# A change to a kernel

A Trainium2 kernel in raw Bass. Each change is traced through the code before it is run; then its result is given, and at the end why.

## The inputs

The reference program's inputs, by name, type and shape:

~~~text
x: float32 [8, 512, 256]
ctx_768: float32 [8, 1024, 192]
L0_xattn_w_q: float32 [256, 1024]
L0_xattn_w_kv: float32 [192, 2048]
L0_xattn_w_out: float32 [1024, 256]
L0_xattn_b_out: float32 [256]
L0_ffn_Wr: float32 [256, 8]
L0_ffn_br: float32 [8]
L0_ffn_W1: float32 [8, 256, 256]
L0_ffn_b1: float32 [8, 256]
L0_ffn_W2: float32 [8, 256, 256]
L0_ffn_b2: float32 [8, 256]
L1_xattn_q_w: float32 [256, 256]
L1_xattn_q_b: float32 [256]
L1_xattn_k_w: float32 [256, 192]
L1_xattn_k_b: float32 [256]
L1_xattn_v_w: float32 [256, 192]
L1_xattn_v_b: float32 [256]
L1_xattn_o_w: float32 [256, 256]
L1_xattn_o_b: float32 [256]
L1_ffn_W_in: float32 [256, 1024]
L1_ffn_b_in: float32 [1024]
L1_ffn_W_out: float32 [1024, 256]
L1_ffn_b_out: float32 [256]
~~~

## The kernel

This version passes the check below. Parts that the changes do not touch are left out, as marked.

~~~python
from contextlib import ExitStack
import concourse.bass as bass
from concourse import mybir
F32 = mybir.dt.float32
F32R = mybir.dt.float32r
I32 = mybir.dt.int32
U32 = mybir.dt.uint32
ALU = mybir.AluOpType
ACT = mybir.ActivationFunctionType
AX = mybir.AxisListType
P = 128
B, NQ, D = 8, 512, 256
# ... lines 13 to 19 left out
NP = H0 // 2
# ... lines 21 to 28 left out
JQ = D // HD1
# ... lines 30 to 42 left out
def pair(b, p):
    return Pair(b, p, p // 2, p % 2)
def pair_in_loop(b, h, u):
    return Pair(b, 2 * h + 1 + u, h + (u + 1) // 2, (1 + u) % 2)
def row_statistics(nc, dve, xb, stats, mv, veps, s_ln, before):
    for qt in range(QT):
        nc.vector.bn_stats(stats[:, qt, :], xb[qt]).then_inc(s_ln, 1)
    dve.wait_ge(s_ln, before + 4)
# ... lines 51 to 53 left out
    dve.wait_ge(s_ln, before + 9)
# ... lines 55 to 63 left out
def first_attention(nc, ident, ones, mhalf, d, wk_parts, ctx_parts, x_next):
    with ExitStack() as ctx:
# ... lines 66 to 69 left out
        def sem(name):
            return ctx.enter_context(nc.semaphore("a0_" + name))
# ... lines 72 to 92 left out
        q_hl = sb("q_hl", [P, 2, 2, NQ], F32R)
        q_hm = sb("q_hm", [P, 2, 2, NQ], F32R)
        prob = sb("prob", [P, RING, 2, NQ])
        prob_sum = sb("prob_sum", [P, 2, NQ])
        o_raw = sb("o_raw", [P, NQ])
        recip = sb("recip", [P, NQ])
        oT = sb("oT", [P, NP, NQ])
        kh_n = sb("kh_n", [P, NK], F32R)
        kl_n = sb("kl_n", [P, NK], F32R)
        ql_n = sb("ql_n", [P, NQ], F32R)
        qz = sb("qz", [P, 2, NQ], F32R)
        mhalves = sb("mhalves", [P, QT, 2, 2])
        mcol = sb("mcol", [P, 2, QT, 2])
        ps_t = [psum(f"t{i}", [P, 2, NQ]) for i in range(2)]
        ps_m = psum("m", [P, 2, 512])
        ps_o = psum("o", [P, NQ])
        ps_x = psum("x", [P, NQ])
        out_banks = [ps_o[:], ps_x[:], ps_m[:, 0, :], ps_m[:, 1, :]]
        s_first = sem("ident_and_first_x")
        s_raw = sem("raw_weights")
        s_wh = sem("weights_high")
        s_wl = sem("weights_low")
        s_ws = sem("wk_parts_stored")
        s_ch = sem("ctx_high")
        s_cl = sem("ctx_low")
        s_cs = sem("ctx_parts_stored")
        s_xin = sem("x_in")
        s_xres = sem("x_res")
        s_xs = sem("x_stored")
        s_const = sem("const")
        s_ctx = sem("ctx_loaded")
        s_w = [sem("w_loaded0"), sem("w_loaded1")]
        s_vp = [sem("v_pair0"), sem("v_pair1")]
        s_ln = sem("ln_steps")
        s_rstd = sem("rstd")
        s_bias = sem("bias_added")
        s_tr = sem("transposed")
        s_xnT = sem("xnT_ready")
        s_vps = sem("v_projected")
        s_va = sem("v_kept_by_act")
        s_vd = sem("v_kept_by_dve")
        s_kq = sem("kq_projected")
        s_hi = sem("kq_split_hi")
        s_lo = sem("kq_split_lo")
        s_stk = sem("kq_stacked")
        s_zero = sem("zero_fills")
        s_mx = sem("max_scores")
        s_max = sem("max_taken")
        s_mcol = sem("max_of_halves")
        s_mrow = sem("max_rows")
        s_mkept = sem("max_rows_kept")
        s_qk = sem("scores")
        s_exp = sem("exp_done")
        s_pv = sem("pv_done")
        s_acc = sem("sums_added")
# ... lines 148 to 153 stand in the diff
        s_x = sem("x_updated")
        ctx_weights = ((ctx_high[:], 0, P), (ctx_low[:], 0, P), (ctx_high[:], 1, P),
                       (ctx_tail[:], 2, P), (ctx_tail[:], 3, P))
        ZEROS = 3
        STACKS = 16 * 12
        raw_v = oT[:, 0:4, :].rearrange("p (c a) n -> p c (a n)", c=2)
        raw_k = oT[:, 4:8, :].rearrange("p (c a) n -> p c (a n)", c=2)
        pieces_k = k_hh[:].rearrange("p u h k -> p (u h) k")
        def split_tasks():
            for raw, out in ((raw_v, wv), (raw_k, pieces_k)):
                yield raw[:, 0, :], out[:, 0, :], None, out[:, 1, :]
                yield raw[0:DC1, 1, :], out[0:DC1, 2, :], out[DC1:P, 2, :], out[0:DC1, 3, :]
        block = ctx.enter_context(nc.Block())
        @block.sync
        def _(sp):
            x_view = d["x"].rearrange("(t p) f -> p t f", p=P)
            x_out = x_next.rearrange("(t p) f -> p t f", p=P)
            sp.dma_start(x_res[:], x_view[:, 0:QT, :]).then_inc(s_first, 16)
            sp.dma_start(ident[:], d["ident"]).then_inc(s_first, 16)
            def load_w(pr, col):
                u = pr.set
                sp.dma_start(wq[:, u], d["wq"][bass.ds(col, 1)].rearrange("a (c k) n -> k (a c) n", k=P)
                             ).then_inc(s_w[u], 16)
                sp.dma_start(wk[:, u, :, :].bitcast(F32),
                             wk_parts[bass.ds(col, 1), :, :, :].rearrange("a p c n -> p (a c) n")
                             ).then_inc(s_w[u], 16)
            def load_weights(nx):
                sp.wait_ge(s_kq, 3 * nx.g - 3)
                load_w(nx, nx.p)
            def load_values(nx):
                sp.wait_ge(s_pv, KT * nx.g)
                sp.dma_start(v_pair[:, nx.set], v_all[:, :, bass.ds(nx.p * P, P)]).then_inc(s_vp[nx.set], 16)
            def stack(nx):
                u = nx.set
                heads = (slice(0, HD0), slice(HD0, P))
                def move(dst, src):
                    sp.dma_start(dst.bitcast(F32), src.bitcast(F32)).then_inc(s_stk, 16)
                sp.wait_ge(s_hi, 3 * nx.g + 1)
                for hd in range(2):
                    move(k_hh[heads[0], u, hd, :], kh_n[heads[hd], :])
                    move(k_hh[heads[1], u, hd, :], kh_n[heads[hd], :])
                sp.wait_ge(s_hi, 3 * nx.g + 3)
                for hd in range(2):
                    move(q_hl[heads[0], u, hd, :], qz[heads[hd], hd, :])
                    move(q_hm[heads[0], u, hd, :], qz[heads[hd], hd, :])
                sp.wait_ge(s_lo, 3 * nx.g + 1)
                for hd in range(2):
                    move(k_lm[heads[0], u, hd, :], kl_n[heads[hd], :])
                sp.wait_ge(s_lo, 3 * nx.g + 3)
                for hd in range(2):
                    move(q_hl[heads[1], u, hd, :], ql_n[heads[hd], :])
            def load_context(b):
                sp.dma_start(ctx_raw[:, 0, :], d["ctxT"][bass.ds(b, 1), 0:P, :].rearrange("a k n -> k (a n)")
                             ).then_inc(s_ctx, 16)
                sp.dma_start(ctx_raw[0:DC1, 1, :],
# ... lines 209 to 213 left out
            def batch(b, first, last):
                if not last:
# ... lines 216 to 224 left out
                load_weights(pair(b, 1))
                load_values(pair(b, 1))
# ... lines 227 to 230 left out
                if not last:
                    sp.wait_ge(s_ln, 14 * (b + 2))
                    load_context(b + 1)
                load_weights(pair(b, 2))
                stack(pair(b, 1))
                load_values(pair(b, 2))
                with sp.Fori(0, NP // 2 - 2) as h:
                    for v in range(2):
                        load_weights(pair_in_loop(b, h, v + 2))
                        stack(pair_in_loop(b, h, v + 1))
                        load_values(pair_in_loop(b, h, v + 2))
                load_weights(pair(b, NP - 1))
                stack(pair(b, NP - 2))
                load_values(pair(b, NP - 1))
                if not last:
                    sp.wait_ge(s_kq, 3 * (NP * (b + 1) - 1))
                    load_w(pair(b + 1, 0), 0)
                stack(pair(b, NP - 1))
                if not last:
                    stack(pair(b + 1, 0))
            load_context(0)
            sp.dma_start(raw_v[:, 0, :], d["wv"][0:P, :]).then_inc(s_raw, 16)
            sp.dma_start(raw_v[0:DC1, 1, :], d["wv"][P:DC, :]).then_inc(s_raw, 16)
            sp.dma_start(raw_k[:, 0, :].rearrange("p (a n) -> p a n", a=NP),
                         d["wk"][:, 0:P, :].rearrange("a k n -> k a n")).then_inc(s_raw, 16)
            sp.dma_start(raw_k[0:DC1, 1, :].rearrange("p (a n) -> p a n", a=NP),
                         d["wk"][:, P:DC, :].rearrange("a k n -> k a n")).then_inc(s_raw, 16)
            sp.dma_start(bout[:], d["bout"]).then_inc(s_const, 16)
            sp.dma_start(wout[:], d["wout"].rearrange("(h p) f -> p h f", p=P)).then_inc(s_const, 16)
            sp.wait_ge(s_wh, 6)
            sp.wait_ge(s_wl, 4)
            sp.wait_ge(s_zero, ZEROS)
            for c in range(4):
                sp.dma_start(wk_parts[:, :, c, :].rearrange("a p n -> p a n"),
                             pieces_k[:, c, :].bitcast(F32).rearrange("p (a n) -> p a n", a=NP)
                             ).then_inc(s_ws, 16)
            sp.wait_ge(s_ws, 64)
            load_w(pair(0, 0), 0)
            stack(pair(0, 0))
            batch(0, True, False)
            with sp.Fori(1, B - 1) as b:
                batch(b, False, False)
            batch(B - 1, False, True)
            store(B - 1)
            sp.wait_ge(s_xs, 16 * B)
            sp.wait_ge(s_cs, 48 * B)
        @block.tensor
        def _(pe):
            def turn_queries(b):
                pe.wait_ge(s_ln, 14 * (b + 1))
                for c in range(DCH):
                    for qt in range(QT):
                        mm = pe.transpose(ps_m[:, c, qt * P:(qt + 1) * P], xn[:, qt, c * P:(c + 1) * P],
                                          ident[:])
                mm.then_inc(s_tr, 1)
            def project_k(pr):
                pe.wait_ge(s_w[pr.set], 32 * pr.loads)
                u = pr.set
                for n in range(2):
                    keys = slice(n * 512, (n + 1) * 512)
                    for context, piece, rows in ctx_weights:
                        mm = pe.matmul(ps_m[:, n, :], wk[0:rows, u, piece, :], context[:, keys],
                                       start=(piece == 0 and context is ctx_weights[0][0]), stop=(piece == 3))
                    mm.then_inc(s_kq, 1)
# ... lines 295 to 301 stand in the diff
                hd, qt, n = c // (MS // 2), c // 2 % QT, c % 2
                if c == 0:
                    pe.wait_ge(s_lo, 3 * pr.g + 1)
                    pe.wait_ge(s_hi, 3 * pr.g + 3)
                elif c >= 2:
                    pe.wait_ge(s_max, MS * pr.g + c - 1)
                pe.matmul(ps_m[:, n, :], qz[:, hd, qt * P:(qt + 1) * P],
                          kh_n[:, n * 512:(n + 1) * 512], start=True, stop=True).then_inc(s_mx, 1)
            def max_rows(pr):
                pe.wait_ge(s_mcol, pr.g + 1)
                pe.wait_ge(s_lo, 3 * pr.g + 3)
                for qt in range(QT):
                    mm = pe.matmul(ps_x[HD0:HD0 + 2, qt * P:(qt + 1) * P], mcol[:, pr.set, qt, :],
                                   ident[:], start=True, stop=True)
                mm.then_inc(s_mrow, 1)
            def scores(pr, t, among=None):
                u = pr.set
                keys = slice(t * P, (t + 1) * P)
                if t == 0:
                    pe.wait_ge(s_stk, STACKS * (pr.g + 1))
                if t >= 2:
                    pe.wait_ge(s_exp, KT * pr.g + t - 1)
                for hd in range(2):
                    pe.matmul(ps_t[t % 2][:, hd, :], k_hh[:, u, hd, keys], q_hl[:, u, hd, :],
                              start=True, stop=False)
                if among is not None:
                    max_scores(*among)
                for hd in range(2):
                    if t == 0:
                        pe.wait_ge(s_mkept, 2 * pr.g + 1 + hd)
                    mm = pe.matmul(ps_t[t % 2][:, hd, :], k_lm[0:HD0 + 2, u, hd, keys],
                                   q_hm[0:HD0 + 2, u, hd, :], start=False, stop=True)
                mm.then_inc(s_qk, 1)
            def probs_v(pr, t):
                pe.wait_ge(s_exp, KT * pr.g + t + 1)
                for hd in range(2):
                    mm = pe.matmul(ps_o[hd * HD0:(hd + 1) * HD0, :],
                                   v_pair[:, pr.set, t, hd * HD0:(hd + 1) * HD0], prob[:, t % RING, hd, :],
                                   start=(t == 0), stop=(t == KT - 1))
                mm.then_inc(s_pv, 1)
            def denominators(pr):
                pe.wait_ge(s_acc, (KT - 1) * (pr.g + 2))
                for hd in range(2):
                    mm = pe.matmul(ps_x[hd * HD0:(hd + 1) * HD0, :], ones[:, 0:HD0],
                                   prob_sum[:, hd, :], start=True, stop=True)
                mm.then_inc(s_den, 1)
            def attend(pr, before, nx, turned=None):
                todo = [(nx, c) for c in range(MS)] if nx is not None else []
                def maxima(count):
                    for _ in range(min(count, len(todo))):
                        max_scores(*todo.pop(0))
                def among():
                    return todo.pop(0) if todo else None
                scores(pr, 0)
# ... lines 356 to 386 stand in the diff
                probs_v(pr, KT - 2)
                probs_v(pr, KT - 1)
            def project_v(b, t):
                if t >= 2:
                    pe.wait_ge(s_va if t % 2 == 0 else s_vd, KT // 2 * b + t // 2)
                for n in range(2):
                    cols = slice(n * 512, (n + 1) * 512)
                    for context, piece, rows in ctx_weights:
                        mm = pe.matmul(ps_t[t % 2][:, n, :], context[:, t * P:(t + 1) * P], wv[0:rows, piece, cols],
                                       start=(piece == 0 and context is ctx_weights[0][0]), stop=(piece == 3))
                mm.then_inc(s_vps, 1)
            def project_out(b):
                pe.wait_ge(s_ot, NP * (b + 1))
                for qt in range(QT):
                    for hp in range(NP):
                        mm = pe.matmul(out_banks[qt][:, 0:D], oT[:, hp, qt * P:(qt + 1) * P],
                                       wout[:, hp, :], start=(hp == 0), stop=(hp == NP - 1))
                    mm.then_inc(s_out, 1)
                pe.wait_ge(s_x, QT * (b + 1))
            def batch(b, last):
                pe.wait_ge(s_va, KT // 2 * (b + 1))
                pe.wait_ge(s_vd, KT // 2 * (b + 1))
                attend(pair(b, 0), None, pair(b, 1))
                with pe.Fori(0, NP // 2 - 1) as h:
                    for u in range(2):
# ... lines 412 to 418 stand in the diff
                    for t in range(KT):
                        if t == 2:
                            pe.wait_ge(s_mkept, 2 * NP * (b + 1) + 2)
                            denominators(pair(b, NP - 1))
                        project_v(b + 1, t)
                project_out(b)
            pe.sem_inc(s_pv, KT)
            pe.sem_inc(s_den, 2)
            pe.wait_ge(s_first, 32)
            turn_queries(0)
            pe.wait_ge(s_xnT, 1)
            pe.wait_ge(s_cl, 2)
            pe.wait_ge(s_wl, 2)
            first = pair(0, 0)
            for t in range(KT):
                project_v(0, t)
                if t == KT // 2 - 1:
                    project_k(first)
                    project_q(first, None)
                for c in FIRST_MAXIMA.get(t, []):
                    max_scores(first, c)
            max_rows(first)
            pe.wait_ge(s_const, 32)
            pe.wait_ge(s_sel, 4)
            with pe.Fori(0, B - 1) as b:
                batch(b, False)
            batch(B - 1, True)
        @block.scalar
        def _(act):
            def exps(pr, t):
                act.wait_ge(s_qk, KT * pr.g + t + 1)
                act.wait_ge(s_pv, KT * (pr.g + 1) + t - RING + 1)
                act.wait_ge(s_acc, (KT - 1) * (pr.g + 1) + (max(t - RING, 1) if t >= RING else t - RING + 1))
                nc.scalar.activation(prob[:, t % RING], ps_t[t % 2][:, :, :], ACT.Exp,
                                     scale=SCALE0).then_inc(s_exp, 1)
            def split_high_k(nx):
                act.wait_ge(s_kq, 3 * nx.g + 2)
                nc.scalar.copy(kh_n[:], ps_m[:].rearrange("p a n -> p (a n)")).then_inc(s_hi, 1)
            def split_high_q(nx):
                act.wait_ge(s_kq, 3 * nx.g + 3)
                for hd in range(2):
                    rows = slice(hd * HD0, (hd + 1) * HD0)
                    nc.scalar.copy(qz[rows, hd, :], ps_x[rows, :]).then_inc(s_hi, 1)
            def keep_max_rows(nx):
                act.wait_ge(s_mrow, nx.g + 1)
                for hd in range(2):
                    nc.scalar.copy(q_hm[HD0:HD0 + 2, nx.set, hd, :], ps_x[HD0:HD0 + 2, :]).then_inc(s_mkept, 1)
            def keep_o(pr):
# ... lines 467 to 472 stand in the diff
                    out, whole = ctx_high[:], ctx_raw[:, 0, :]
# ... lines 474 to 494 stand in the diff
                keep_o(pr)
            def keep_turned(b):
                act.wait_ge(s_tr, b + 1)
                nc.scalar.copy(xnT[:], ps_m[:]).then_inc(s_xnT, 1)
            def keep_v(b, t):
# ... lines 500 to 519 stand in the diff
                    nc.scalar.mul(k_lm[HD0:HD0 + 2, u, hd, :],
                                  ident[HD0:HD0 + 2, HD0 + hd:HD0 + hd + 1].to_broadcast([2, NK]), -1.0
                                  ).then_inc(s_sel, 1)
            for c in range(2):
                split_context_high(0, c)
            act.wait_ge(s_raw, 64)
            for whole, high, second, _low in split_tasks():
                nc.scalar.copy(high, whole).then_inc(s_wh, 1)
                if second is not None:
                    nc.scalar.copy(second, whole).then_inc(s_wh, 1)
            keep_turned(0)
            keep_v(0, 0)
            keep_v(0, 2)
            act.wait_ge(s_ws, 64)
            first = pair(0, 0)
            act.wait_ge(s_zero, ZEROS)
            split_high_k(first)
            split_high_q(first)
            keep_v(0, 4)
            keep_v(0, 6)
            keep_max_rows(first)
            with act.Fori(0, B - 1) as b:
                batch(b, False)
            batch(B - 1, True)
        @block.vector
        def _(dve):
            rows = [x_in[:, qt, :] for qt in range(QT)]
            first_rows = [x_res[:, qt, :] for qt in range(QT)]
            def split_context_low(b, c):
                dve.wait_ge(s_ch, 2 * b + c + 1)
                if c == 0:
                    low, whole, high = ctx_low[:], ctx_raw[:, 0, :], ctx_high[:]
                else:
                    low, whole, high = ctx_tail[DC1:P, :], ctx_raw[0:DC1, 1, :], ctx_tail[0:DC1, :]
                nc.vector.tensor_tensor(low, whole, high, ALU.subtract).then_inc(s_cl, 1)
            def split_low(nx):
                dve.wait_ge(s_hi, 3 * nx.g + 1)
                nc.vector.tensor_tensor(kl_n[:], ps_m[:].rearrange("p a n -> p (a n)"), kh_n[:],
                                        ALU.subtract).then_inc(s_lo, 1)
                for hd in range(2):
                    dve.wait_ge(s_hi, 3 * nx.g + 2 + hd)
                    rows = slice(hd * HD0, (hd + 1) * HD0)
                    nc.vector.tensor_tensor(ql_n[rows, :], ps_x[rows, :], qz[rows, hd, :],
                                            ALU.subtract).then_inc(s_lo, 1)
            def take_max(nx, c):
                dve.wait_ge(s_mx, MS * nx.g + c + 1)
                hd, qt, n = c // (MS // 2), c // 2 % QT, c % 2
                nc.vector.tensor_reduce(mhalves[:, qt, hd, n:n + 1], ps_m[:, n, :],
                                        AX.X, ALU.max).then_inc(s_max, 1)
            def join_max(nx):
# ... lines 570 to 578 stand in the diff
                nc.vector.tensor_tensor(oT[:, pr.p, :] if isinstance(pr.p, int) else
                                        oT[:, bass.ds(pr.p, 1), :].rearrange("p a n -> p (a n)"),
                                        o_raw[:], recip[:], ALU.mult).then_inc(s_ot, 1)
            def attend(before, nx, split=None):
                if before is not None:
                    invert(before)
                    normalise(before)
                if nx is not None:
                    split_low(nx)
                    for c in range(MS):
                        if split is not None and c == MS // 2:
                            split_context_low(split, 0)
                        take_max(nx, c)
                    join_max(nx)
                    if split is not None:
                        split_context_low(split, 1)
            def keep_v(b, t):
                dve.wait_ge(s_vps, KT * b + t + 1)
                nc.vector.tensor_copy(v_all[:, t, :], ps_t[1][:].rearrange("p a n -> p (a n)")
                                      ).then_inc(s_vd, 1)
            def batch(b, last):
                if not last:
                    dve.wait_ge(s_tr, b + 1)
                    dve.wait_ge(s_xin, 16 * (b + 1))
                    normalise_rows(nc, dve, rows, stats, mv, veps, rstd, xn, s_ln, s_rstd,
                                   b + 1, b + 2)
                attend(None, pair(b, 1))
                with dve.Fori(0, NP // 2 - 2) as h:
                    attend(pair_in_loop(b, h, -1), pair_in_loop(b, h, 1))
                    attend(pair_in_loop(b, h, 0), pair_in_loop(b, h, 2))
                attend(pair(b, NP - 4), pair(b, NP - 2))
                attend(pair(b, NP - 3), pair(b, NP - 1), split=None if last else b + 1)
                attend(pair(b, NP - 2), None if last else pair(b + 1, 0))
                if not last:
                    dve.wait_ge(s_vp[0], 16 * (NP // 2) * (b + 1))
                    dve.wait_ge(s_vp[1], 16 * (NP // 2) * (b + 1))
                    keep_v(b + 1, 1)
                invert(pair(b, NP - 1))
                normalise(pair(b, NP - 1))
                if not last:
                    for t in range(3, KT, 2):
                        keep_v(b + 1, t)
                dve.wait_ge(s_bias, b + 1)
                for qt in range(QT):
                    dve.wait_ge(s_out, QT * b + qt + 1)
                    nc.vector.tensor_tensor(x_res[:, qt, :], out_banks[qt][:, 0:D], x_res[:, qt, :], ALU.add
                                            ).then_inc(s_x, 1)
            dve.wait_ge(s_first, 32)
            normalise_rows(nc, dve, first_rows, stats, mv, veps, rstd, xn, s_ln, s_rstd, 0, 1)
            for c in range(2):
                split_context_low(0, c)
            for n, (whole, high, _second, low) in enumerate(split_tasks()):
                dve.wait_ge(s_wh, n // 2 * 3 + n % 2 + 1)
                nc.vector.tensor_tensor(low, whole, high, ALU.subtract).then_inc(s_wl, 1)
            first = pair(0, 0)
# ... lines 634 to 645 left out
        def _(pool):
# ... lines 647 to 657 left out
            def add_probs(g):
                acc = prob_sum[:]
                for t in range(1, KT):
                    pool.wait_ge(s_exp, KT * g + t + 1)
                    if t == 1:
                        pool.wait_ge(s_den, g + 2)
# ... lines 664 to 667 left out
            def batch(b, last):
                if not last:
# ... lines 670 to 681 left out
def experts(nc, x_sb, ident, mhalf, d, x_before):
    with ExitStack() as ctx:
# ... lines 684 to 687 left out
        def sem(name):
            return ctx.enter_context(nc.semaphore("e_" + name))
# ... lines 690 to 765 left out
        def _(pe):
# ... lines 767 to 782 left out
            def two_batches(i, last):
                for u in range(2):
# ... lines 785 to 796 left out
                    if not (last and u):
# ... lines 798 to 812 left out
        def _(act):
            def keep_turned(b):
                act.wait_ge(s_tr, b + 1)
                nc.scalar.copy(xnT[:, :, bass.ds(b * NQ, NQ)], ps_tr[:]).then_inc(s_xnT, 1)
            def two_batches(i, last):
                for u in range(2):
# ... lines 819 to 826 left out
                    if not (last and u):
# ... lines 828 to 872 left out
        def _(pool):
# ... lines 874 to 878 left out
            def two_batches(i, last):
                for u in range(2):
                    b = 2 * i + u
                    if not (last and u):
# ... lines 883 to 898 left out
def second_attention(nc, x_sb, ident, mhalf, d, ctx_parts, x_dram, spare, s_win, s_xs):
    with ExitStack() as ctx:
# ... lines 901 to 904 left out
        def sem(name):
            return ctx.enter_context(nc.semaphore("a1_" + name))
# ... lines 907 to 934 left out
        recip = sb("recip", [P, JQ])
# ... lines 936 to 942 left out
        ps_x = psum("x", [P, NQ])
        out_banks = [ps_o[:], ps_x[:], ps_m[:, 0, :], ps_m[:, 1, :]]
# ... lines 945 to 968 left out
        s_qk = sem("scores")
# ... lines 970 to 972 left out
        s_rec = sem("recip_done")
        s_on = sem("o_normalised")
        s_otr = sem("o_transposed")
        s_ot = sem("oT_ready")
# ... lines 977 to 1057 left out
        def _(pe):
            def turn_queries(b, c):
                pe.wait_ge(s_ln, 14 * (b + 1))
                for qt in range(QT):
                    mm = pe.transpose(ps_x[:, qt * P:(qt + 1) * P], xn[:, qt, c * P:(c + 1) * P], ident[:])
                mm.then_inc(s_tr, 1)
            def project(G, n, c, between=None):
                if c > 0:
                    pe.wait_ge(s_lo, 3 * G + c)
                if c < 2:
                    keys = slice(c * 512, (c + 1) * 512)
                    for step, (context, piece, rows) in enumerate(ctx_weights):
                        mm = pe.matmul(ps_x[:], wvp[0:rows, piece, n, :], context[:, keys],
# ... lines 1071 to 1074 left out
                else:
                    pe.matmul(ps_x[:], wqp[:, 0, n, :], xnT[:, 0, :], start=True, stop=False)
                    if between:
                        between(1)
                    pe.matmul(ps_x[:], wqp[:, 1, n, :], xnT[:, 1, :], start=False, stop=True).then_inc(s_kq, 1)
# ... lines 1080 to 1088 left out
            def max_rows(G, u):
                pe.wait_ge(s_mc, G + 1)
                for qt in range(QT):
                    mm = pe.matmul(ps_x[3 * QD:3 * QD + GH, qt * P:(qt + 1) * P], mcol[:, u, qt, :], ident[:],
                                   start=True, stop=True)
                mm.then_inc(s_mrow, 1)
            def scores(G, u, t, j):
                keys = slice(t * P, (t + 1) * P)
                if t > 0:
                    pe.wait_ge(s_exp, 2 * KT * G + 2 * t + j - 1)
                else:
                    pe.wait_ge(s_mkept, 2 * G + 1 + j)
                for h in range(2):
                    mm = pe.matmul(ps_t[j][:, h, :], vs[:, u, 2 * j + h, keys], qs[:, u, 2 * j + h, :],
                                   start=True, stop=True)
                mm.then_inc(s_qk, 1)
            def probs_v(G, n, t):
                pe.wait_ge(s_exp, 2 * KT * G + 2 * t + 2)
                for h in range(GH):
                    mm = pe.matmul(ps_o[QD * h:QD * (h + 1), :], v_all[:, t, GH * n + h, :],
                                   prob[:, t % RB, h, :], start=(t == 0), stop=(t == KT - 1))
                mm.then_inc(s_pv, 1)
            def attend(b, n, left):
                G, u = NG * b + n, n % 2
                todo = list(range(CMB)) if n < NG - 1 or left else []
                def maxima(count):
                    for _ in range(min(count, len(todo))):
                        max_scores(G + 1, (n + 1) % 2, todo.pop(0))
                ahead = n < NG - 2 or left
                maxima(2)
                pe.wait_ge(s_st[u], STACK * (2 * b + n // 2 + 1))
                for t in range(KT):
                    odd = t in (1, 3, 5)
                    if odd:
                        maxima(1)
                    scores(G, u, t, 0)
                    maxima(1)
                    scores(G, u, t, 1)
                    if t < KT - 1:
                        maxima(1)
                    if t == 1:
                        pe.wait_ge(s_oraw, G)
                    if t >= 1:
                        probs_v(G, n, t - 1)
                        if t < KT - 1:
                            maxima(1)
                    if ahead and n == 2 and t in (0, 2):
                        if t == 2:
                            pe.wait_ge(s_lo, 3 * (G + 2) + 1)
                        turn_queries(b + 1, t // 2)
                    if odd:
                        if ahead:
                            if n == 2 and t < 5:
                                pe.wait_ge(s_xnT, DCH * (b + 1) + t // 2 + 1)
                                pe.wait_ge(s_ctx, 48 * (b + 2))
                            project(G + 2, (n + 2) % NG, t // 2, maxima)
                        else:
                            maxima(1)
                        maxima(1)
                assert not todo
                if n < NG - 1 or left:
                    if ahead:
                        pe.wait_ge(s_lo, 3 * (G + 3))
                    max_rows(G + 1, (n + 1) % 2)
                probs_v(G, n, KT - 1)
# ... lines 1154 to 1167 left out
            def batch(b, left):
                pe.wait_ge(s_vk, KT * (b + 1))
                for n in range(NG):
                    attend(b, n, left)
# ... lines 1172 to 1179 left out
                pe.wait_ge(s_ot, b + 1)
# ... lines 1181 to 1213 left out
        def _(act):
# ... lines 1215 to 1219 left out
            def split_high(G, n, c):
# ... lines 1221 to 1223 left out
                nc.scalar.activation(out, ps_x[:], ACT.Identity,
                                     bias=(bvp if c < 2 else bqp)[:, n:n + 1]).then_inc(s_hi, 1)
            def keep_turned(b, c):
                act.wait_ge(s_tr, DCH * b + c + 1)
                nc.scalar.copy(xnT[:, c, :].rearrange("p (j r) -> p r j", j=JQ),
                               ps_x[:].rearrange("p (r j) -> p r j", j=JQ)).then_inc(s_xnT, 1)
            def keep_max_rows(G, u):
                act.wait_ge(s_mrow, G + 1)
                for j in range(2):
                    nc.scalar.copy(qs[3 * QD:3 * QD + GH, u, 2 * j:2 * j + 2, :],
                                   ps_x[3 * QD:3 * QD + GH, :].unsqueeze(1).to_broadcast([GH, 2, NQ])
                                   ).then_inc(s_mkept, 1)
            def attend(b, n, left):
                G, u = NG * b + n, n % 2
                ahead = n < NG - 2 or left
                if ahead:
                    act.wait_ge(s_st[u], STACK * (2 * b + n // 2 + 1))
                for t in range(KT):
                    exps(G, t, 0)
                    exps(G, t, 1)
                    if ahead and n == 2 and t in (0, 2):
                        keep_turned(b + 1, t // 2)
                    if ahead and t in (1, 3, 5):
                        split_high(G + 2, (n + 2) % NG, t // 2)
                if n < NG - 1 or left:
                    keep_max_rows(G + 1, (n + 1) % 2)
            def batch(b, left):
                for n in range(NG):
                    attend(b, n, left)
                act.wait_ge(s_otr, b + 1)
                nc.scalar.copy(oT[:], ps_m[:]).then_inc(s_ot, 1)
            act.wait_ge(s_raw, 64)
            for whole, high, second, _low in split_tasks():
                nc.scalar.copy(high, whole).then_inc(s_wh, 1)
                if second is not None:
                    nc.scalar.copy(second, whole).then_inc(s_wh, 1)
# ... lines 1260 to 1277 left out
        def _(dve):
            def rows_of(b):
                return [x_sb[:, bass.ds(b * QT + qt, 1), :].rearrange("p a f -> p (a f)") for qt in range(QT)]
            def split_low(G, n, c):
# ... lines 1282 to 1285 left out
                nc.vector.scalar_tensor_tensor(low, ps_x[:], (bvp if c < 2 else bqp)[:, n:n + 1], high,
# ... lines 1287 to 1300 left out
            def divide(G, n):
                dve.wait_ge(s_oraw, G + 1)
                nc.vector.reciprocal(recip[:], o_rows[:, :, HD1]).then_inc(s_rec, 1)
                dve.wait_ge(s_rec, G + 1)
                nc.vector.tensor_tensor(o_n[:, n, :].rearrange("p (j f) -> p j f", j=JQ), o_rows[:, :, 0:HD1],
                                        recip[:].unsqueeze(2).to_broadcast([P, JQ, HD1]), ALU.mult
                                        ).then_inc(s_on, 1)
            def attend(b, n, left):
                G, u = NG * b + n, n % 2
                ahead = n < NG - 2 or left
                if n < NG - 1 or left:
                    for c in range(CMB):
                        if c == 2 and n > 0:
                            keep_o(G - 1)
                        if c == 5 and n > 0:
                            divide(G - 1, n - 1)
                        if ahead and c in LOWS:
                            if c == LOWS[0]:
                                dve.wait_ge(s_st[u], STACK * (2 * b + n // 2 + 1))
                            split_low(G + 2, (n + 2) % NG, LOWS.index(c))
                        take_max(G + 1, (n + 1) % 2, c)
                    combine(G + 1, (n + 1) % 2)
                elif n > 0:
                    keep_o(G - 1)
                    divide(G - 1, n - 1)
# ... lines 1326 to 1332 left out
            def batch(b, left):
                for n in range(NG):
                    attend(b, n, left)
# ... lines 1336 to 1388 left out
def round_clipped(nc, dve, out, in_, scale, least, most, sem, before):
    nc.vector.tensor_scalar(out, in_, scale, least, ALU.mult, ALU.max).then_inc(sem, 1)
    dve.wait_ge(sem, before + 1)
    nc.vector.tensor_scalar(out, out, most, MAGIC, ALU.min, ALU.add).then_inc(sem, 1)
    dve.wait_ge(sem, before + 2)
    nc.vector.tensor_scalar(out, out, MAGIC, None, ALU.subtract).then_inc(sem, 1)
def quantised_layer(nc, ident, ones, mhalf, d, x_dram, out, spare, s_win, s_xs):
    x_view = x_dram.rearrange("(t p) f -> p t f", p=P)
    out_view = out.rearrange("(t p) f -> p t f", p=P)
    with ExitStack() as ctx:
        def sb(name, shape, dt=F32, to=ctx):
            return to.enter_context(nc.sbuf_tensor("f_" + name, shape, dt))
        def quantise_weights(dve, w, whole, top, s, inv, loaded, need, s_wq):
# ... lines 1402 to 1407 left out
            nc.vector.reciprocal(s[:], top[:]).then_inc(s_wq, 1)
# ... lines 1409 to 1411 left out
            nc.vector.reciprocal(inv[:], s[:]).then_inc(s_wq, 1)
# ... lines 1413 to 1423 left out
        def sem(name):
            return ctx.enter_context(nc.semaphore("f_" + name))
# ... lines 1426 to 1441 left out
        def whole_amax(block, key, cols, steps, turned):
            part, row, low, every, scale, inv = amax[key]
            @block.tensor
            def _(pe):
                pe.wait_ge(steps, 1)
                pe.transpose(ps_a[0:1, 0:P], part[:], ident[:]).then_inc(turned, 1)
                pe.wait_ge(steps, 3)
                pe.matmul(ps_a[:, P:P + 1], ones[0:1, :], low[:], start=True, stop=True).then_inc(turned, 1)
            @block.vector
            def _(dve):
                nc.vector.tensor_reduce(part[:], cols[:], AX.X, ALU.max).then_inc(steps, 1)
                dve.wait_ge(turned, 1)
# ... lines 1454 to 1456 left out
                dve.wait_ge(turned, 2)
                nc.vector.tensor_copy(every[:], ps_a[:, P:P + 1]).then_inc(steps, 1)
                dve.wait_ge(steps, 4)
                nc.vector.reciprocal(every[:], every[:]).then_inc(steps, 1)
# ... lines 1461 to 1463 left out
                nc.vector.reciprocal(inv[:], scale[:]).then_inc(steps, 1)
# ... lines 1465 to 1467 left out
        with ExitStack() as ab:
            win = sb("win", [P, DCH, FF], F32R, to=ab)
            xnT = sb("xnT", [P, DCH, B * NQ], to=ab)
            with ExitStack() as a:
# ... lines 1472 to 1490 left out
                with nc.Block() as block:
# ... lines 1492 to 1526 left out
                    def _(act):
                        for r in range(2):
                            act.wait_ge(s_wt, r + 1)
                            nc.scalar.copy(win[:, :, r * 512:(r + 1) * 512], ps_w[:]).then_inc(s_wk, 1)
                        with act.Fori(0, B) as b:
                            act.wait_ge(s_tr, b + 1)
                            nc.scalar.copy(xnT[:, :, bass.ds(b * NQ, NQ)], ps_tr[:]).then_inc(s_xnT, 1)
# ... lines 1534 to 1582 left out
            with nc.Block() as block:
# ... lines 1584 to 1617 left out
                def _(pe):
                    with pe.Fori(0, B // 2) as i:
                        for u in range(2):
                            b = 2 * i + u
                            pe.wait_ge(s_xlo, b + 1)
                            for ft in range(FFT):
# ... lines 1624 to 1627 left out
                                for c in range(DCH):
                                    for part in (x_high, x_low):
                                        mm = pe.matmul(ps_h[:, ft % 4, :], win[:, c, ft * P:(ft + 1) * P],
                                                       part[:, u, c, :], start=(c == 0 and part is x_high),
                                                       stop=(c == DCH - 1 and part is x_low))
# ... lines 1633 to 1676 left out
        with nc.Block() as block:
# ... lines 1678 to 1696 left out
            def _(dve):
# ... lines 1698 to 1717 left out
                def batch(b, u, before, after):
                    for k in range(CH):
# ... lines 1720 to 1725 left out
                        if before and k == 1:
# ... lines 1727 to 1875 left out
~~~

## The check

Each version is built for the chip and then run in the instruction-level simulator with its race detector on. The run must end, and the outputs must be finite and agree with the reference within bounds. A version can fail by a data race, a semaphore race, a deadlock, NaN or inf, wrong values, a read of memory that it has not written, or a refusal by the build. The simulator fills memory that was never written with NaN and refuses most reads of bytes that still belong to an earlier tile. The race detector takes semaphore waits and drains, with what follows from them, as order. Queue order serves between TensorE's matmuls and transposes, except in the row-tile case below; on another engine it does not order a compute instruction's write after an earlier compute instruction's read, whatever the distance. It also counts as data races, when nothing orders them, two engines on one PSUM bank and 32-partition quadrant, reads included; two matmuls from different row tiles of one tiling mode into one bank and quadrant; and two Pool instructions in which different Q7 cores both read or both write the same 16 partitions, the cores being counted from each operand's start partition. A wait on an engine's compute instruction covers its earlier compute instructions. Most reads of SBUF or PSUM bytes last written under another tensor's name are refused, padding included.

## Change 1, to the kernel above

~~~diff
--- before.py
+++ after.py
@@ -148,6 +148,7 @@
         s_sel = sem("selectors")
         s_oraw = sem("o_raw_kept")
         s_den = sem("den_done")
+        s_dkept = sem("den_kept")
         s_rec = sem("recip_done")
         s_ot = sem("oT_ready")
         s_out = sem("out_projected")
@@ -295,7 +296,7 @@
             def project_q(pr, before):
                 u = pr.set
                 if before is not None:
-                    pe.wait_ge(s_rec, before.g + 1)
+                    pe.wait_ge(s_dkept, before.g + 1)
                 pe.matmul(ps_x[:], wq[:, u, 0, :], xnT[:, 0, :], start=True, stop=False)
                 pe.matmul(ps_x[:], wq[:, u, 1, :], xnT[:, 1, :], start=False, stop=True).then_inc(s_kq, 1)
             def max_scores(pr, c):
@@ -356,31 +357,35 @@
                 if turned is not None:
                     turn_queries(turned)
                 scores(pr, 1)
-                if before is not None:
-                    denominators(before)
                 if turned is not None:
                     pe.wait_ge(s_xnT, turned + 1)
                     pe.wait_ge(s_cl, 2 * (turned + 1))
                 if nx is not None:
                     project_k(nx)
                 scores(pr, 2)
-                if nx is not None:
-                    project_q(nx, before)
-                scores(pr, 3)
                 pe.wait_ge(s_vp[pr.set], 16 * pr.loads)
+                if before is not None:
+                    denominators(before)
                 pe.wait_ge(s_oraw, pr.g)
                 probs_v(pr, 0)
                 probs_v(pr, 1)
+                scores(pr, 3)
+                if nx is not None:
+                    project_q(nx, before)
+                scores(pr, 4)
                 maxima(2)
-                for t in (4, 6):
-                    scores(pr, t, among())
-                    maxima(2)
-                    scores(pr, t + 1, among())
-                    maxima(2)
-                    probs_v(pr, t - 2)
-                    probs_v(pr, t - 1)
-                    if t == 4:
-                        maxima(2)
+                scores(pr, 5, among())
+                maxima(2)
+                probs_v(pr, 2)
+                probs_v(pr, 3)
+                maxima(2)
+                scores(pr, 6, among())
+                maxima(2)
+                scores(pr, 7, among())
+                maxima(2)
+                probs_v(pr, 4)
+                probs_v(pr, 5)
+                maxima(3)
                 assert not todo
                 if nx is not None:
                     max_rows(nx)
@@ -412,7 +417,7 @@
                         attend(pair_in_loop(b, h, u), pair_in_loop(b, h, u - 1), pair_in_loop(b, h, u + 1))
                 if last:
                     attend(pair(b, NP - 1), pair(b, NP - 2), None)
-                    pe.wait_ge(s_rec, NP * b + NP - 1)
+                    pe.wait_ge(s_dkept, NP * b + NP - 1)
                     denominators(pair(b, NP - 1))
                 else:
                     attend(pair(b, NP - 1), pair(b, NP - 2), pair(b + 1, 0), turned=b + 1)
@@ -467,6 +472,10 @@
                 act.wait_ge(s_pv, KT * (pr.g + 2))
                 act.wait_ge(s_ot, pr.g)
                 nc.scalar.copy(o_raw[:], ps_o[:]).then_inc(s_oraw, 1)
+            def keep_den(pr):
+                act.wait_ge(s_den, pr.g + 3)
+                act.wait_ge(s_ot, pr.g)
+                nc.scalar.copy(recip[:], ps_x[:]).then_inc(s_dkept, 1)
             def split_context_high(b, c):
                 act.wait_ge(s_ctx, 32 * (b + 1))
                 if c == 0:
@@ -474,21 +483,23 @@
                 else:
                     out, whole = ctx_tail[0:DC1, :], ctx_raw[0:DC1, 1, :]
                 nc.scalar.copy(out, whole).then_inc(s_ch, 1)
-            def attend(pr, nx, turned=None, split=None):
+            def attend(pr, before, nx, turned=None, split=None):
                 for t in range(KT):
                     exps(pr, t)
-                    if split is not None and t in (2, 7):
-                        if t == 2:
+                    if split is not None and t in (4, 7):
+                        if t == 4:
                             act.wait_ge(s_kq, 3 * NP * split)
                             act.wait_ge(s_cs, 48 * split)
                         split_context_high(split, t // 7)
+                    if t == 2 and before is not None:
+                        keep_den(before)
                     if nx is None:
                         continue
                     if t == 0 and turned is not None:
                         keep_turned(turned)
                     if t == 1:
                         split_high_k(nx)
-                    if t == 2:
+                    if t == 3:
                         split_high_q(nx)
                 if nx is not None:
                     keep_max_rows(nx)
@@ -500,20 +511,23 @@
                 act.wait_ge(s_vps, KT * b + t + 1)
                 nc.scalar.copy(v_all[:, t, :], ps_t[0][:].rearrange("p a n -> p (a n)")).then_inc(s_va, 1)
             def batch(b, last):
-                attend(pair(b, 0), pair(b, 1))
+                attend(pair(b, 0), None, pair(b, 1))
                 with act.Fori(0, NP // 2 - 2) as h:
                     for u in range(2):
-                        attend(pair_in_loop(b, h, u), pair_in_loop(b, h, u + 1))
-                attend(pair(b, NP - 3), pair(b, NP - 2))
-                attend(pair(b, NP - 2), pair(b, NP - 1), split=None if last else b + 1)
+                        attend(pair_in_loop(b, h, u), pair_in_loop(b, h, u - 1), pair_in_loop(b, h, u + 1))
+                attend(pair(b, NP - 3), pair(b, NP - 4), pair(b, NP - 2))
+                attend(pair(b, NP - 2), pair(b, NP - 3), pair(b, NP - 1), split=None if last else b + 1)
                 if last:
-                    attend(pair(b, NP - 1), None)
+                    attend(pair(b, NP - 1), pair(b, NP - 2), None)
+                    keep_den(pair(b, NP - 1))
                 else:
-                    attend(pair(b, NP - 1), pair(b + 1, 0), turned=b + 1)
+                    attend(pair(b, NP - 1), pair(b, NP - 2), pair(b + 1, 0), turned=b + 1)
                     act.wait_ge(s_vp[0], 16 * (NP // 2) * (b + 1))
                     act.wait_ge(s_vp[1], 16 * (NP // 2) * (b + 1))
                     for t in range(0, KT, 2):
                         keep_v(b + 1, t)
+                        if t == 0:
+                            keep_den(pair(b, NP - 1))
             act.wait_ge(s_first, 32)
             for hd in range(2):
                 for u in range(2):
@@ -570,9 +584,8 @@
                 dve.wait_ge(s_max, MS * (nx.g + 1))
                 nc.vector.tensor_reduce(mcol[:, nx.set], mhalves[:], AX.X, ALU.max).then_inc(s_mcol, 1)
             def invert(pr):
-                dve.wait_ge(s_den, pr.g + 3)
-                dve.wait_ge(s_ot, pr.g)
-                nc.vector.reciprocal(recip[:], ps_x[:]).then_inc(s_rec, 1)
+                dve.wait_ge(s_dkept, pr.g + 1)
+                nc.vector.reciprocal(recip[:], recip[:]).then_inc(s_rec, 1)
             def normalise(pr):
                 dve.wait_ge(s_rec, pr.g + 1)
                 dve.wait_ge(s_oraw, pr.g + 1)
~~~

### Trace

1. Hunks in order:
   - New semaphore `s_dkept`.
   - `project_q` waits `s_dkept` rather than `s_rec` before it writes `ps_x`.
   - PE `attend` moves `denominators(before)` behind `scores(pr, 2)` and the `s_vp` wait. `probs_v` 0 and 1 go before `scores(pr, 3)`, `project_q` goes after it, and the maxima are dealt out anew (`ps_m`).
   - The last batch waits `s_dkept` before its final denominators.
   - ACT gains `keep_den`: `ps_x` to `recip`.
   - ACT `attend` gains `before`. The context split moves from t=2 to t=4, `keep_den` runs at t=2, and `split_high_q` moves to t=3.
   - ACT `batch` passes `before`, with `keep_den` for the last pair at the batch end or after `keep_v(b + 1, 0)`.
   - DVE `invert` works in place on `recip` after `s_dkept`.

2. Semaphore numbers. `s_den` starts at 2, so `denominators(g)` brings it to g+3, which is what `keep_den` waits for. `keep_den(g)` brings `s_dkept` to g+1. `project_q` waits `before.g + 1` and `invert` waits `pr.g + 1`; both match. In the last batch `NP * b + NP - 1` is the count after pair NP-2, the pair whose denominators must leave `ps_x` first. Only ACT increments `s_dkept`, so no two engines' increments can meet one wait.

3. Does every pair get exactly one `keep_den`, in order? The H0-dependent NP is not printed, so NP=8 is taken as an example.
   - Pair 0 has `before` None.
   - The ACT loop of `NP // 2 - 2` = 2 trips handles pairs 1 to 4. `pair_in_loop(b, h, u - 1)` at h=0, u=0 gives p=0; at h=1, u=1 it gives p=3.
   - Then come 5 with before 4 (NP-4), 6 with 5, and 7 with 6, and pair 7 itself is kept at the batch end.

   In general the loop ends at NP-4, so the calls written out continue correctly. PE issues `denominators` in the same order.

4. `recip` hazards. DVE `normalise(g-1)` reads `recip` and increments `s_ot` to g. `keep_den(g)` has `act.wait_ge(s_ot, pr.g)`, so that read precedes the ACT write. The in-place reciprocal waits `s_dkept`, and `normalise(g)` waits `s_rec`. The `s_ot` wait removed from `invert` is carried through ACT. ACT write after ACT write passes through the DVE chain. Closed by the `s_ot` wait.

5. `ps_x` hazards. Before `denominators(before)` the bank holds `max_rows(pr)`, which ACT copies. `scores(pr, 0)` waits `s_mkept` up to `2 * pr.g + 2`, so the copy is done. `keep_den` reads all 128 partitions, and the two matmuls write 0:64 and 64:128 (HD0 is 64 by the two halves of P). `project_q` then waits `s_dkept`. `split_high_q` waits `s_kq`, and DVE's low split follows each `s_hi`. `max_rows(nx)` waits `s_lo` 3g+3. No second engine touches `ps_x` during the ACT read; meanwhile PE writes `ps_o` and `ps_t`.

6. `ps_x` with `before` None. In attend of pair 0, `project_q(nx, None)` does not wait. For b≥1, `project_out` finished with `pe.wait_ge(s_x, ...)`, so DVE has read `out_banks`. Does `project_out` overtake `keep_den` of pair NP-1? It waits `s_ot` `NP * (b + 1)`, which follows normalise, invert and therefore `s_dkept`. Closed. For b=0, `s_mkept` covers the bank.

7. Deadlock in a middle attend.
   - PE: scores 0, 1, project_k, scores 2 (needs exp 0), denominators, probs 0 and 1 (need exps 0 and 1), scores 3 (needs exp 1), project_q (needs `keep_den`), scores 4 (needs exp 2), then max c=0 (needs `s_hi` 3g+3).
   - ACT: exps 0, 1, high_k, exps 2, keep_den, exps 3, high_q, exps 4.

   Exps 2 waits `s_pv` `KT*(g+1)+3-RING`. For RING of 3 or more that is met by the previous pair; for 2 it needs probs 0. Either way PE reaches it without `keep_den`. `keep_den` needs denominators, issued before any wait on `s_dkept`. Exps 3 needs scores 3 and at most probs 0 or 1, all before `project_q`. High_q needs `project_q`, whose `s_dkept` came before exps 3. Then max c=0 proceeds. No cycle.

8. Pool. The sum at t=1 waits `s_den` g+2, that is denominators(g-1), now later than before. Which exps needs it? With t≥RING exps waits at least one sum of this pair. Denominators stands ahead of scores 3 and needs only sums of the previous pair (`(KT - 1) * (before.g + 2)`). Even RING=2 at exps 2 would be served.

9. The moved `s_vp` wait now stands before denominators. `load_values(pr)` waits `s_pv` `KT * pr.g`, met by pair g-2, and SP's earlier `stack(pr-1)` waits on splits of the previous attend. For pair 0 the load is in lines left out. The printed `load_values(pair(b, 1))` follows `load_weights(pair(b, 1))`, whose wait `3g-3` is already met when pair 0's projections exist; nothing printed makes SP wait for this attend's `project_q`.

10. Maxima count. The index formula with QT=4 gives MS=16. New: 2, 1+2, 2, 1+2, 1+2, 3 = 16; `assert not todo` holds, and `nx` None leaves an empty list. Each c≥2 waits `s_max` for c-2, so bank `n` of `ps_m` is free. c=0 waits both `s_lo` and `s_hi`.

11. Context split. In attend(NP-2), t=4 waits `s_kq` `3 * NP * split`, equal to `3*nx.g + 3`, which `split_high_q` at t=3 already waited for. Left at t=2 it would have stood before exps 3, so the move fits. `t // 7` gives 0 then 1. DVE stops at c=8 for `s_ch`. PE feels that only at c=10, which waits `take_max` 8 and sits inside scores 7; ACT's t=4 needs scores 4, probs 1 at most, and SP's stores. `ctx_high` readers are finished by the `s_kq` wait. Part 1 comes after exps 7, while `join_max`, and so `max_rows`, precedes DVE's second split. No cycle.

12. Between batches. PE: project_v 0, 1, denominators, project_v 2 (needs `s_va` for keep_v 0). ACT: keep_v 0, keep_den, keep_v 2. DVE: keep_v 1, invert, normalise, keep_v 3. PE reaches denominators after only project_v 0 and 1; then `keep_den` and `invert` run; project_v 3 waits keep_v 1, and 4 waits keep_v 2. `keep_den`'s `s_ot` `NP*(b+1)-1` comes from DVE's previous attend. All advance. In the last batch the final denominators follow `s_dkept`, then ACT's trailing `keep_den`.

13. Order of `ps_o` and `prob`. `probs_v(pr, 0)` still follows `s_oraw` `pr.g`, and ACT's `keep_o(before)` ends the previous attend. Each `exps` still waits `s_pv` for its slot.

14. Legality. ACT reads fp32 PSUM and writes fp32 SBUF, which the Trainium skill's PSUM page allows, and `[P, NQ]` of 512 elements is one bank. DVE reciprocal, SBUF to the same SBUF bytes exactly, has no partial overlap. There is one more semaphore, of the 256 on the core, of which some are reserved. The values are the same up to an fp32 copy.

15. The riskiest new access is ACT's write of `recip` against `normalise` of the pair before; `act.wait_ge(s_ot, pr.g)` closes it. Second is PE's reuse of `ps_x`, closed by the `s_dkept` wait. Remaining doubt lies in the left-out SP and Pool lines. The forecast is a pass.

Verdict before the run: it passes the check (chance of passing: 90 in 100).

### Result

The version passed the check. It also gave the right result on a Trainium2 chip.

## Why change 1 passed

A near version deadlocked:

~~~text
DeadlockException: Deadlock detected!
simulate(): machine quiescent with 14 timeline(s) still parked — deadlock:
  Core 0: PE waits for ACT, ACT waits for PE.
  The program has branches, so an instruction said to be still to come may never run.
  Core 0: PE is stuck at I-1468 (Matmult, kernel.py:300): a0_den_kept (Sem143) is 5 and must be >= 6. ACT I-2799 (TensorCopy, kernel.py:478) adds 1 on each pass of its loop, and ACT is stuck in that loop at I-3123; 11 more instructions would add to it.
[cut]
~~~

From that version to this one:

~~~diff
--- before.py
+++ after.py
@@ -487,6 +487,6 @@
                 for t in range(KT):
                     exps(pr, t)
-                    if split is not None and t in (2, 7):
-                        if t == 2:
+                    if split is not None and t in (4, 7):
+                        if t == 4:
                             act.wait_ge(s_kq, 3 * NP * split)
                             act.wait_ge(s_cs, 48 * split)
~~~

The easiest place to break is ACT's `attend(pair(b, NP - 2), ...)`, where the context split waits `act.wait_ge(s_kq, 3 * NP * split)`. There `nx` is pair NP-1, so that count, equal to `3 * nx.g + 3`, is met only by `project_q(nx, before)`. PE now issues that projection only after `pe.wait_ge(s_dkept, before.g + 1)`, and ACT itself raises `s_dkept` in `keep_den(before)` at t == 2. ACT must therefore run `keep_den` before it waits for `s_kq`. The code decides this: one in-order instruction stream cannot pass its own wait. `if t == 4:` keeps the order right.

The near version made the split at t == 2, and the split block stands above `keep_den` in the loop body. The message fits the first batch: `a0_den_kept` is 5 and must be at least 6, which is `before.g + 1` for pair 5, with NP = 8. Five `keep_den` calls (pairs 0 to 4) had run. ACT's instruction I-3123 is likely the `s_kq` wait; the message does not name its semaphore.

In the passing order, `keep_den` needs `s_den` and `s_ot`. PE issues `denominators(before)` ahead of `project_q`, and DVE's earlier `normalise` supplies `s_ot`. The write of `recip` against the older read is ordered by `act.wait_ge(s_ot, pr.g)`, and the reuse of `ps_x` by the `s_dkept` wait.

The trace in hindsight. The forecast was right. Steps 7 and 11 decided it: denominators, `keep_den`, `project_q`, `split_high_q`, then the split's wait, which `3*nx.g + 3` already satisfies. Step 11 missed the near fault: "it would have stood before exps 3" is true, but the cycle comes from standing before `keep_den`. Step 9 is false in "waits on splits of the previous attend": before `load_values(pr)`, `stack` of pair pr-1 waits on splits made in the attend of pr-2. Step 11's "probs 1 at most" holds only for RING of at least 3; the wait is for 5-RING products, and RING is not printed. Steps 3, 8 and 9 leaned on left-out lines (NP, Pool, the first loads); the message fits NP = 8, and the pass settles the simulator outcome of the rest.

To carry over. When work is moved onto an engine that also holds waits in the same loop body, check that each wait there does not need, through another engine, an increment which the same engine issues only further down.
